# Overlapping the Fourier branch's phase and mixing work with the inverse fractional transform, by reordering all four compute engines' streams

A Trainium2 kernel in raw Bass, reviewed for correctness before it was run.

## The reference

~~~python
import numpy as np
import jax
import jax.numpy as jnp
def _softmax(x, axis=-1):
    return jax.nn.softmax(x, axis=axis)
def _gelu(x):
    return jax.nn.gelu(x, approximate=True)
def _silu(x):
    return jax.nn.silu(x)
def _sigmoid(x):
    return jax.nn.sigmoid(x)
def _layernorm(x, axis=-1, eps=1e-5):
    m = jnp.mean(x, axis=axis, keepdims=True)
    v = jnp.var(x, axis=axis, keepdims=True)
    return (x - m) / jnp.sqrt(v + eps)
def _scatter_add(tgt, idx, src, axis=0):
    return tgt.at[idx].add(src)
def _segment_sum(src, seg, n):
    return jax.ops.segment_sum(src, seg, n)
kernel_name = 'mk_conv_preact_d2_conv_nchw192_226302'
def setup_inputs(seed: int = 0):
    np.random.seed(seed)
    _w = jnp.asarray
    def _rec_inputs():
        import jax
        import jax.numpy as jnp
        _gk = jax.random.key(seed)
        x = -4.65e-05 + 0.9999 * jax.random.normal(jax.random.fold_in(_gk, 1), (16, 192, 128, 128), jnp.float32)
        return x
    x = _rec_inputs()
    def _L0_conv_setup():
        import jax, jax.numpy as jnp
        import numpy as np
        from jax import lax
        key = jax.random.key(seed)
        k1, k2, k3 = jax.random.split(key, 3)
        B, C, H, W = (16, 192, 128, 128)
        x = jax.random.normal(k1, (B, C, H, W), dtype=jnp.float32)
        fan_in = 9.0
        bound = 1.0 / np.sqrt(fan_in)
        w = jax.random.uniform(k2, (1, 1, 3, 3), jnp.float32, -bound, bound)
        b = jax.random.uniform(k3, (1,), jnp.float32, -bound, bound)
        return {'x': x, 'w': w, 'b': b}
    _L0_conv_all = _L0_conv_setup()
    _L0_conv_in = {k: v for k, v in _L0_conv_all.items() if k in ('w', 'b', )}
    del _L0_conv_all
    def _L1_conv_setup():
        import jax, jax.numpy as jnp
        import numpy as np
        import math
        C64 = jnp.complex64
        def _fftconv_full(a, kern):
            L = a.shape[-1] + kern.shape[0] - 1
            A = jnp.fft.fft(a, n=L, axis=-1)
            K = jnp.fft.fft(kern.astype(a.dtype), n=L)
            return jnp.fft.ifft(A * K, axis=-1)
        def _centered_ifft(f):
            N = f.shape[-1]
            shft = (np.arange(N) + int(np.fix(N / 2))) % N
            inv = np.argsort(shft)
            g = jnp.fft.ifft(f[..., shft], axis=-1) * math.sqrt(N)
            return g[..., inv].astype(f.dtype)
        def _sincinterp(f):
            N = f.shape[-1]
            y = jnp.zeros(f.shape[:-1] + (2 * N - 1,), f.dtype).at[..., ::2].set(f)
            kern = jnp.asarray(np.sinc(np.arange(-(2 * N - 3), 2 * N - 2) / 2.0).astype(np.complex64))
            return _fftconv_full(y, kern)[..., 2 * N - 3:4 * N - 4]
        def _frft_chirp(f, a):
            N = f.shape[-1]
            alpha = a * math.pi / 2
            tana2, sina = (math.tan(alpha / 2), math.sin(alpha))
            fi = _sincinterp(f)
            pad = jnp.zeros(f.shape[:-1] + (N - 1,), f.dtype)
            fp = jnp.concatenate([pad, fi, pad], axis=-1)
            n = np.arange(-2 * N + 2, 2 * N - 1).astype(np.float64)
            chrp = jnp.asarray(np.exp(-1j * math.pi / N * tana2 / 4 * n ** 2).astype(np.complex64))
            fp = chrp * fp
            c = math.pi / N / sina / 4
            m = np.arange(-(4 * N - 4), 4 * N - 3).astype(np.float64)
            kern = jnp.asarray(np.exp(1j * c * m ** 2).astype(np.complex64))
            ret = _fftconv_full(fp, kern)[..., 4 * N - 4:8 * N - 7] * math.sqrt(c / math.pi)
            ret = chrp * ret
            phase = np.complex64(np.exp(-1j * (1 - a) * math.pi / 4))
            return phase * ret[..., N - 1:3 * N - 2:2]
        def _frft_last(f, a):
            if a < 0.5:
                f = _centered_ifft(f)
                a = a + 1.0
            return _frft_chirp(f, a)
        def _frft2d(x, a):
            t = _frft_last(x, a)
            return jnp.swapaxes(_frft_last(jnp.swapaxes(t, -1, -2), a), -1, -2)
        def _c1x1(x, w, b=None):
            y = jnp.einsum('nchw,oc->nohw', x, w)
            return y if b is None else y + b[None, :, None, None]
        def _c3x3(x, w, b):
            y = jax.lax.conv_general_dilated(x, w, (1, 1), 'SAME', dimension_numbers=('NCHW', 'OIHW', 'NCHW'))
            return y + b[None, :, None, None]
        def _forward(x, conv1_w, mag_s_w, mag_s_b, mag_f_w, mag_f_b, mag_w, mag_b, pha_w, pha_b, conv_0_w, conv_0_b, conv_1_w, conv_1_b, conv2_w):
            angle = 0.5
            alpha = math.cos(angle * math.pi / 2)
            N, C, H, W = x.shape
            H1, W1 = (int(H * alpha), int(W * alpha))
            x1 = _c1x1(x, conv1_w)
            C1, C0 = (C // 4, C // 4 // 3)
            x_0, x_05, x_1 = (x1[:, :C0], x1[:, C0:C1 - C0], x1[:, C1 - C0:C1])
            h0, w0 = ((H - H1) // 2, (W - W1) // 2)
            mask1 = jnp.zeros((H, W), jnp.float32).at[h0:h0 + H1, w0:w0 + W1].set(1.0)
            mask2 = 1.0 - mask1
            Fre = _frft2d(x_05.astype(C64), angle)
            mag, pha = (jnp.abs(Fre), jnp.angle(Fre))
            mag_out = _c1x1(_c3x3(mag * mask1, mag_s_w, mag_s_b) * mask1 + _c1x1(mag * mask2, mag_f_w, mag_f_b) * mask2, mag_w, mag_b)
            pha_out = _c1x1(pha, pha_w, pha_b)
            Fre_out = jax.lax.complex(mag_out * jnp.cos(pha_out), mag_out * jnp.sin(pha_out))
            ifrft = jnp.abs(_frft2d(Fre_out, -angle))
            fre = jnp.fft.rfft2(x_1)
            fm, fp = (jnp.abs(fre), jnp.angle(fre))
            mo = _c1x1(fm, conv_1_w, conv_1_b)
            po = _c1x1(fp, conv_1_w, conv_1_b)
            x_1o = jnp.fft.irfft2(jax.lax.complex(mo * jnp.cos(po), mo * jnp.sin(po)), s=(H, W))
            x_0o = _c1x1(x_0, conv_0_w, conv_0_b)
            return _c1x1(jnp.concatenate([x_0o, ifrft, x_1o], axis=1), conv2_w)
        key = jax.random.key(seed)
        ks = jax.random.split(key, 16)
        N, C, H, W, Co = (4, 192, 128, 128, 192)
        C1, C0 = (C // 4, C // 4 // 3)
        Cm = C1 - 2 * C0
        s = 0.05
        r = lambda k, sh: jax.random.normal(k, sh, jnp.float32)
        return {'x': r(ks[0], (N, C, H, W)), 'conv1_w': r(ks[1], (C1, C)) * s, 'mag_s_w': r(ks[2], (Cm, Cm, 3, 3)) * s, 'mag_s_b': r(ks[3], (Cm,)) * s, 'mag_f_w': r(ks[4], (Cm, Cm)) * s, 'mag_f_b': r(ks[5], (Cm,)) * s, 'mag_w': r(ks[6], (Cm, Cm)) * s, 'mag_b': r(ks[7], (Cm,)) * s, 'pha_w': r(ks[8], (Cm, Cm)) * s, 'pha_b': r(ks[9], (Cm,)) * s, 'conv_0_w': r(ks[10], (C0, C0)) * s, 'conv_0_b': r(ks[11], (C0,)) * s, 'conv_1_w': r(ks[12], (C0, C0)) * s, 'conv_1_b': r(ks[13], (C0,)) * s, 'conv2_w': r(ks[14], (Co, C1)) * s}
    _L1_conv_all = _L1_conv_setup()
    _L1_conv_in = {k: v for k, v in _L1_conv_all.items() if k in ('conv1_w', 'mag_s_w', 'mag_s_b', 'mag_f_w', 'mag_f_b', 'mag_w', 'mag_b', 'pha_w', 'pha_b', 'conv_0_w', 'conv_0_b', 'conv_1_w', 'conv_1_b', 'conv2_w', )}
    del _L1_conv_all
    return {
        "x": x,
        "L0_conv_w": _L0_conv_in["w"],
        "L0_conv_b": _L0_conv_in["b"],
        "L1_conv_conv1_w": _L1_conv_in["conv1_w"],
        "L1_conv_mag_s_w": _L1_conv_in["mag_s_w"],
        "L1_conv_mag_s_b": _L1_conv_in["mag_s_b"],
        "L1_conv_mag_f_w": _L1_conv_in["mag_f_w"],
        "L1_conv_mag_f_b": _L1_conv_in["mag_f_b"],
        "L1_conv_mag_w": _L1_conv_in["mag_w"],
        "L1_conv_mag_b": _L1_conv_in["mag_b"],
        "L1_conv_pha_w": _L1_conv_in["pha_w"],
        "L1_conv_pha_b": _L1_conv_in["pha_b"],
        "L1_conv_conv_0_w": _L1_conv_in["conv_0_w"],
        "L1_conv_conv_0_b": _L1_conv_in["conv_0_b"],
        "L1_conv_conv_1_w": _L1_conv_in["conv_1_w"],
        "L1_conv_conv_1_b": _L1_conv_in["conv_1_b"],
        "L1_conv_conv2_w": _L1_conv_in["conv2_w"],
    }
def reference(x, L0_conv_w, L0_conv_b, L1_conv_conv1_w, L1_conv_mag_s_w, L1_conv_mag_s_b, L1_conv_mag_f_w, L1_conv_mag_f_b, L1_conv_mag_w, L1_conv_mag_b, L1_conv_pha_w, L1_conv_pha_b, L1_conv_conv_0_w, L1_conv_conv_0_b, L1_conv_conv_1_w, L1_conv_conv_1_b, L1_conv_conv2_w):
    import jax
    import jax.numpy as jnp
    def _L0_conv_ref(x, w, b):
        import jax, jax.numpy as jnp
        import numpy as np
        from jax import lax
        B, C, H, W = x.shape
        xr = x.reshape(B * C, 1, H, W)
        y = lax.conv_general_dilated(xr, w, window_strides=(1, 1), padding=((1, 1), (1, 1)), dimension_numbers=('NCHW', 'OIHW', 'NCHW'))
        y = y + b[None, :, None, None]
        return y.reshape(B, C, H, W)
    def _L1_conv_ref(x, conv1_w, mag_s_w, mag_s_b, mag_f_w, mag_f_b, mag_w, mag_b, pha_w, pha_b, conv_0_w, conv_0_b, conv_1_w, conv_1_b, conv2_w):
        import jax, jax.numpy as jnp
        import numpy as np
        import math
        C64 = jnp.complex64
        def _fftconv_full(a, kern):
            L = a.shape[-1] + kern.shape[0] - 1
            A = jnp.fft.fft(a, n=L, axis=-1)
            K = jnp.fft.fft(kern.astype(a.dtype), n=L)
            return jnp.fft.ifft(A * K, axis=-1)
        def _centered_ifft(f):
            N = f.shape[-1]
            shft = (np.arange(N) + int(np.fix(N / 2))) % N
            inv = np.argsort(shft)
            g = jnp.fft.ifft(f[..., shft], axis=-1) * math.sqrt(N)
            return g[..., inv].astype(f.dtype)
        def _sincinterp(f):
            N = f.shape[-1]
            y = jnp.zeros(f.shape[:-1] + (2 * N - 1,), f.dtype).at[..., ::2].set(f)
            kern = jnp.asarray(np.sinc(np.arange(-(2 * N - 3), 2 * N - 2) / 2.0).astype(np.complex64))
            return _fftconv_full(y, kern)[..., 2 * N - 3:4 * N - 4]
        def _frft_chirp(f, a):
            N = f.shape[-1]
            alpha = a * math.pi / 2
            tana2, sina = (math.tan(alpha / 2), math.sin(alpha))
            fi = _sincinterp(f)
            pad = jnp.zeros(f.shape[:-1] + (N - 1,), f.dtype)
            fp = jnp.concatenate([pad, fi, pad], axis=-1)
            n = np.arange(-2 * N + 2, 2 * N - 1).astype(np.float64)
            chrp = jnp.asarray(np.exp(-1j * math.pi / N * tana2 / 4 * n ** 2).astype(np.complex64))
            fp = chrp * fp
            c = math.pi / N / sina / 4
            m = np.arange(-(4 * N - 4), 4 * N - 3).astype(np.float64)
            kern = jnp.asarray(np.exp(1j * c * m ** 2).astype(np.complex64))
            ret = _fftconv_full(fp, kern)[..., 4 * N - 4:8 * N - 7] * math.sqrt(c / math.pi)
            ret = chrp * ret
            phase = np.complex64(np.exp(-1j * (1 - a) * math.pi / 4))
            return phase * ret[..., N - 1:3 * N - 2:2]
        def _frft_last(f, a):
            if a < 0.5:
                f = _centered_ifft(f)
                a = a + 1.0
            return _frft_chirp(f, a)
        def _frft2d(x, a):
            t = _frft_last(x, a)
            return jnp.swapaxes(_frft_last(jnp.swapaxes(t, -1, -2), a), -1, -2)
        def _c1x1(x, w, b=None):
            y = jnp.einsum('nchw,oc->nohw', x, w)
            return y if b is None else y + b[None, :, None, None]
        def _c3x3(x, w, b):
            y = jax.lax.conv_general_dilated(x, w, (1, 1), 'SAME', dimension_numbers=('NCHW', 'OIHW', 'NCHW'))
            return y + b[None, :, None, None]
        def _forward(x, conv1_w, mag_s_w, mag_s_b, mag_f_w, mag_f_b, mag_w, mag_b, pha_w, pha_b, conv_0_w, conv_0_b, conv_1_w, conv_1_b, conv2_w):
            angle = 0.5
            alpha = math.cos(angle * math.pi / 2)
            N, C, H, W = x.shape
            H1, W1 = (int(H * alpha), int(W * alpha))
            x1 = _c1x1(x, conv1_w)
            C1, C0 = (C // 4, C // 4 // 3)
            x_0, x_05, x_1 = (x1[:, :C0], x1[:, C0:C1 - C0], x1[:, C1 - C0:C1])
            h0, w0 = ((H - H1) // 2, (W - W1) // 2)
            mask1 = jnp.zeros((H, W), jnp.float32).at[h0:h0 + H1, w0:w0 + W1].set(1.0)
            mask2 = 1.0 - mask1
            Fre = _frft2d(x_05.astype(C64), angle)
            mag, pha = (jnp.abs(Fre), jnp.angle(Fre))
            mag_out = _c1x1(_c3x3(mag * mask1, mag_s_w, mag_s_b) * mask1 + _c1x1(mag * mask2, mag_f_w, mag_f_b) * mask2, mag_w, mag_b)
            pha_out = _c1x1(pha, pha_w, pha_b)
            Fre_out = jax.lax.complex(mag_out * jnp.cos(pha_out), mag_out * jnp.sin(pha_out))
            ifrft = jnp.abs(_frft2d(Fre_out, -angle))
            fre = jnp.fft.rfft2(x_1)
            fm, fp = (jnp.abs(fre), jnp.angle(fre))
            mo = _c1x1(fm, conv_1_w, conv_1_b)
            po = _c1x1(fp, conv_1_w, conv_1_b)
            x_1o = jnp.fft.irfft2(jax.lax.complex(mo * jnp.cos(po), mo * jnp.sin(po)), s=(H, W))
            x_0o = _c1x1(x_0, conv_0_w, conv_0_b)
            return _c1x1(jnp.concatenate([x_0o, ifrft, x_1o], axis=1), conv2_w)
        return _forward(x, conv1_w, mag_s_w, mag_s_b, mag_f_w, mag_f_b, mag_w, mag_b, pha_w, pha_b, conv_0_w, conv_0_b, conv_1_w, conv_1_b, conv2_w)
    def _gn(v, G=32, eps=1e-5):
        B_, C_, H_, W_ = v.shape
        g = v.reshape(B_, G, C_ // G, H_, W_)
        m = jnp.mean(g, axis=(2, 3, 4), keepdims=True)
        s = jnp.var(g, axis=(2, 3, 4), keepdims=True)
        return ((g - m) / jnp.sqrt(s + eps)).reshape(v.shape)
    def _ln_c(v, eps=1e-6):
        m = jnp.mean(v, axis=1, keepdims=True)
        s = jnp.var(v, axis=1, keepdims=True)
        return (v - m) / jnp.sqrt(s + eps)
    def _ln_t(v, eps=1e-5):
        m = jnp.mean(v, axis=-1, keepdims=True)
        s = jnp.var(v, axis=-1, keepdims=True)
        return (v - m) / jnp.sqrt(s + eps)
    def _to_tokens(v):
        B_, C_, H_, W_ = v.shape
        return v.reshape(B_, C_, H_ * W_).transpose(0, 2, 1)
    def _from_tokens(t, like):
        B_, C_, H_, W_ = like.shape
        return t.transpose(0, 2, 1).reshape(B_, C_, H_, W_)
    x = x + _L0_conv_ref(_gn(x), L0_conv_w, L0_conv_b)
    x = x + _L1_conv_ref(_gn(x), L1_conv_conv1_w, L1_conv_mag_s_w, L1_conv_mag_s_b, L1_conv_mag_f_w, L1_conv_mag_f_b, L1_conv_mag_w, L1_conv_mag_b, L1_conv_pha_w, L1_conv_pha_b, L1_conv_conv_0_w, L1_conv_conv_0_b, L1_conv_conv_1_w, L1_conv_conv_1_b, L1_conv_conv2_w)
    return x
_drawn_inputs = setup_inputs
def setup_inputs(seed=0):
    import zlib
    import numpy as np
    out = dict(_drawn_inputs(seed))
    spreads = {}
    factors = {'L1_conv_mag_s_w': 7.838,
     'L1_conv_mag_s_b': 8.0,
     'L1_conv_mag_f_w': 8.0,
     'L1_conv_mag_f_b': 8.0,
     'L1_conv_mag_w': 8.0,
     'L1_conv_mag_b': 8.0,
     'L1_conv_pha_w': 8.0,
     'L1_conv_pha_b': 64.0,
     'L1_conv_conv_0_b': 4.945,
     'L1_conv_conv_1_b': 64.0,
     'L1_conv_conv_1_w': 2.871}
    for name, (base, spread) in spreads.items():
        noise = np.random.default_rng([zlib.crc32(name.encode()), seed]).standard_normal(out[name].shape)
        drawn = base * np.exp(spread * noise) if base else spread * noise
        out[name] = jnp.asarray(drawn.astype(out[name].dtype))
    for name, factor in factors.items():
        out[name] = (out[name] * factor).astype(out[name].dtype)
    return out
~~~

## The kernel before

This version passed the check below.

Parts that the change does not touch are left out, as marked.

~~~python
import math
from contextlib import ExitStack
import numpy as np
import concourse.bass as bass
from concourse import mybir
N, C, H, W = 16, 192, 128, 128
G, CG = 32, 6
Q = 4
LOADS = 4
GQ, CQ = G // Q, C // Q
C1, C0 = C // 4, C // 12
HALF = C // 2
KW = W // 2 + 1
LO = (H - int(H * math.cos(math.pi / 4))) // 2
BOX = int(H * math.cos(math.pi / 4))
WB = 8
WO = WB - 2
NBOX = BOX // WO
T = 2 * (C1 + 1)
EPS = 1e-5
ROUND = 12582912.0
TWO_PI = 6.283185
# ... lines 23 to 49 left out
def constant_tables():
# ... lines 51 to 82 left out
    lane12[[C1, 2 * C1 + 1]] = np.tile(np.eye(2), (1, CG))
# ... lines 84 to 115 left out
def build(nc, x, tables, once, at, l0_w, l0_b, w1, w1_t, ws, ws_b, wf_in, wf_b, ww_t, ww_b,
          wp_t, wp_b, w0_t, w0_b, wc_t, wc_b, w2_t, out):
    f32 = mybir.dt.float32
    ALU = mybir.AluOpType
    ACT = mybir.ActivationFunctionType
    AX = mybir.AxisListType
    ctx = ExitStack()
    with ctx:
        def sb(name, shape):
            return ctx.enter_context(nc.sbuf_tensor(name, shape, f32))
        def sem(name):
            return ctx.enter_context(nc.semaphore(name))
# ... lines 128 to 130 left out
        FT = len(range(0, KW, WB)) * 128
# ... lines 132 to 136 left out
        ps = ctx.enter_context(nc.psum_tensor("ps", [128, 8, 512], f32))
# ... lines 138 to 211 left out
        S = {k: sem(k) for k in (
# ... lines 213 to 216 left out
            "plane_1", "plane_1_out", "plane_2", "plane_2_out",
            "squares", "square_sum", "magnitude", "inverse", "tangent", "arctan", "sign", "fold", "flip", "phase",
            "turned", "turned_out", "box_turned", "box_turned_out", "mag_mixed", "mixed_out",
            "box_mixed", "box_mixed_out", "whole", "fraction", "sine", "z_im", "z_re",
            "back_1", "back_1_out", "back_2", "back_squares", "back_copied",
            "abs_sum", "abs_done", "t_turned", "t_turned_act", "t_turned_dve", "final", "final_out", "link")}
        loaded = [sem(f"loaded{q}") for q in range(Q)]
        stored = [sem(f"stored{q}") for q in range(Q)]
        x_v = x.rearrange("n c h w -> n h c w")
        out_v = out.rearrange("n c h w -> n h c w")
        NW = 26
# ... lines 228 to 234 left out
        PAIRS = C0 // 2
        FIRST, COLS = (C0, 2 * C0), (W, KW)
# ... lines 237 to 246 left out
        SLICES = [(0, 0, 32), (0, 32, 64), (0, 64, 96), (0, 96, 128), (1, 0, 32), (1, 32, KW)]
        NS = len(SLICES)
# ... lines 249 to 251 left out
        UNITS = [(0, 32 * t, 4) for t in range(4)] + [(1, 0, 4), (1, 32, 4), (1, KW - WB, 1)]
        UNIT_SLICE = (0, 1, 2, 3, 4, 5, 5)
        NU = len(UNITS)
# ... lines 255 to 260 left out
        FINAL = [(0, CQ, 8), (CQ, CQ, 8), (2 * CQ, 2 * CQ, 4)]
        FINAL_UNITS = [(c, m, w, v) for c, m, w in FINAL for v in range(W // (2 * w))]
        NF = len(FINAL_UNITS)
        READY = (8, 16, 32, 32)
# ... lines 265 to 291 left out
        def _(pe):
# ... lines 293 to 330 left out
            with pe.Fori(0, N) as n:
# ... lines 332 to 383 left out
                    k, cols = u // PAIRS, COLS[u // PAIRS]
                    name = "dft_w" if k else "frft"
                    pe.wait_ge(S["plane_1_out"], n * 2 * PAIRS + u + 1)
                    if u >= 2:
                        pe.wait_ge(S["plane_2_out"], n * 2 * PAIRS + u - 1)
                    for i in range(2):
                        o = ps[:, 2 + u % 2, i * 2 * cols:(i + 1) * 2 * cols]
                        a = hop[:, u % 2, i * 256:(i + 1) * 256]
                        mm(o, a[:, 0:128], real_row(name), start=True, stop=False)
                        last = mm(o, a[:, 128:256], imag_row(name), start=False, stop=True)
                    last.then_inc(S["plane_2"], 1)
                for u in range(2 * PAIRS):
                    plane_1(u)
                    if u >= 1:
                        plane_2(u - 1)
                plane_2(2 * PAIRS - 1)
                pe.wait_ge(S["plane_2_out"], n * 2 * PAIRS + 2 * PAIRS)
                def turn_unit(j):
                    k, a, blocks = UNITS[j]
                    pe.wait_ge(S["phase"], n * NS + UNIT_SLICE[j] + 1)
                    if j >= 1:
                        pe.wait_ge(S["turned_out"], n * NU + j)
                    for m in range(2):
                        for i in range(blocks):
                            c = C0 * (a + WB * i)
                            last = turn(ps[:, 4 + m, i * 128:(i + 1) * 128], buf(k, 2 + m)[:, c:c + C0 * WB], ident)
                    last.then_inc(S["turned"], 1)
                def mix_unit(j):
                    k, a, blocks = UNITS[j]
                    pe.wait_ge(S["turned_out"], n * NU + j + 1)
                    if j >= 1:
                        pe.wait_ge(S["mixed_out"], n * NU + j)
                    for m, weights in enumerate((blk_c, blk_c) if k else (blk_f, blk_p)):
                        for i in range(blocks):
                            last = mm(ps[:, 6 + m, i * 128:(i + 1) * 128],
                                      turned_at(j, m)[:, i * 128:(i + 1) * 128], weights[:], start=True, stop=True)
                    last.then_inc(S["mag_mixed"], 1)
                def turn_box(t):
                    if t >= 2:
                        pe.wait_ge(S["box_turned_out"], n * 4 + t - 1)
                    for i, j in enumerate(range(4 * t, min(4 * t + 4, NBOX))):
                        c = C0 * (LO - 1 + WO * j)
                        last = turn(ps[:, t % 2, i * 128:(i + 1) * 128], work_r[:, 2, c:c + C0 * WB], ident)
                    last.then_inc(S["box_turned"], 1)
                def conv_box(t):
                    for i in range(5):
                        o = ps[:, 1 + t, i * C0 * WO:(i + 1) * C0 * WO]
                        for dy in range(3):
                            last = mm(o, boxed[:, 5 * t + i, dy:dy + 128], blk_s[:, dy, :],
                                      start=dy == 0, stop=dy == 2)
                    last.then_inc(S["box_mixed"], 1)
                turn_unit(0)
                turn_unit(1)
                turn_box(0)
                mix_unit(0)
                turn_unit(2)
                turn_box(1)
                turn_box(2)
                mix_unit(1)
                turn_unit(3)
                turn_box(3)
                mix_unit(2)
                turn_unit(4)
                mix_unit(3)
                pe.wait_ge(S["box_turned_out"], n * 4 + 4)
                for t in range(3):
                    conv_box(t)
                turn_unit(5)
                mix_unit(4)
                turn_unit(6)
                mix_unit(5)
                mix_unit(6)
                def back_1(u):
                    k, p = divmod(u, PAIRS)
                    cols, name = COLS[k], "idft_h" if k else "ifrft"
                    if u == 0:
                        pe.wait_ge(S["z_re"], n * NS + 4)
                        pe.wait_ge(S["z_im"], n * NS + 4)
                    if u == PAIRS:
                        pe.wait_ge(S["z_re"], n * NS + NS)
                        pe.wait_ge(S["z_im"], n * NS + NS)
                    if u >= 2:
                        pe.wait_ge(S["back_1_out"], n * 2 * PAIRS + u - 1)
                    for i in range(2):
                        o = ps[0:cols, u % 2, i * 256:(i + 1) * 256]
                        mm(o, planes_of(k, 0)[:, 2 * p + i, :], real_row(name), start=True, stop=False)
                        last = mm(o, planes_of(k, 1)[:, 2 * p + i, :], imag_row(name), start=False, stop=True)
                    last.then_inc(S["back_1"], 1)
                def back_2(u):
                    k, cols = u // PAIRS, COLS[u // PAIRS]
                    pe.wait_ge(S["back_1_out"], n * 2 * PAIRS + u + 1)
                    if u >= 2 and u - 2 < PAIRS:
                        pe.wait_ge(S["back_squares"], n * PAIRS + u - 1)
                    elif u >= 2:
                        pe.wait_ge(S["back_copied"], n * PAIRS + u - 1 - PAIRS)
                    re, im = (tab("idft_w_re", KW), tab("idft_w_im", KW)) if k else (real_row("ifrft"), imag_row("ifrft"))
                    wide = 128 if k else 256
                    for i in range(2):
                        a = hop[0:cols, u % 2, i * 256:(i + 1) * 256]
                        o = ps[:, 2 + u % 2, i * wide:(i + 1) * wide]
                        mm(o, a[:, 0:128], re, start=True, stop=False)
                        last = mm(o, a[:, 128:256], im, start=False, stop=True)
                    last.then_inc(S["back_2"], 1)
                for u in range(2 * PAIRS):
                    back_1(u)
                    if u >= 1:
                        back_2(u - 1)
                back_2(2 * PAIRS - 1)
                pe.wait_ge(S["back_copied"], n * PAIRS + PAIRS)
                pe.wait_ge(S["abs_done"], n + 1)
                for t in range(16):
                    if t >= 4:
                        pe.wait_ge(S["t_turned_act" if t % 2 == 0 else "t_turned_dve"], n * 8 + t // 2 - 1)
                    for i in range(4):
                        j = 4 * t + i
                        last = turn(ps[0:T, t % 4, i * 128:(i + 1) * 128], mix[:, 2 * j:2 * j + 2, :], ident)
                    last.then_inc(S["t_turned"], 1)
                pe.wait_ge(S["t_turned_act"], n * 8 + 8)
                pe.wait_ge(S["t_turned_dve"], n * 8 + 8)
                turned = work_r[:].rearrange("p a (b h) -> p (a b) h", h=128)
                for u, (c, m, w, v) in enumerate(FINAL_UNITS):
                    if u >= 4:
                        pe.wait_ge(S["final_out"], n * NF + u - 3)
                    for bank in range(2):
                        o = ps[:, 2 * (u % 4) + bank, 0:w * m].rearrange("p (c w) -> p c w", w=w)
                        for i in range(w // 2):
                            last = mm(o[:, :, 2 * i:2 * i + 2], turned[0:T, (2 * v + bank) * (w // 2) + i, :],
                                      blk_o[0:T, c:c + m, :], start=i == 0, stop=True, skip_group_check=True)
                    last.then_inc(S["final"], 1)
        @block.scalar
        def _(act):
            act.wait_ge(S["setup_dve"], 3)
            with act.Fori(0, N) as n:
                def centre(g):
                    nc.scalar.activation(image[:, group(g), :], image[:, group(g), :], ACT.Identity,
                                         bias=nmean0[:, g:g + 1]).then_inc(S["centred"], 1)
                def x_sd(q):
                    act.wait_ge(S["x_var"], n * Q + q + 1)
                    nc.scalar.activation(tiny[:, 0:GQ], ps[:, 5, 0:GQ], ACT.Sqrt, bias=eps_t[:]).then_inc(S["x_sd"], 1)
                x_sd(0)
                for q in range(Q):
                    act.wait_ge(S["x_rstd"], n * Q + q + 1)
                    for g in range(GQ):
                        centre(q * GQ + g)
                    if q + 1 < Q:
                        x_sd(q + 1)
                act.wait_ge(S["y_var"], n + 1)
                nc.scalar.activation(tiny[:], ps[:, 5, 0:G], ACT.Sqrt, bias=eps_t[:]).then_inc(S["y_sd"], 1)
                for b in range(32):
                    act.wait_ge(S["y_turned"], n * 32 + b + 1)
                    if b >= 4:
                        act.wait_ge(S["mixed"], n * 32 + b - 3)
                    nc.scalar.copy(work_r[0:HALF, b % 4, 0:512], ps[0:HALF, 2 + 2 * (b % 3), :]).then_inc(S["turned_a"], 1)
                act.wait_ge(S["mixed"], n * 32 + 32)
                pa = n * 2 * PAIRS
                def plane_1_out(u):
                    act.wait_ge(S["plane_1"], pa + u + 1)
                    if u >= 2:
                        act.wait_ge(S["plane_2"], pa + u - 1)
                    nc.scalar.copy(hop[:, u % 2, :], ps[:, u % 2, :]).then_inc(S["plane_1_out"], 1)
                def plane_2_out(u):
                    p = u - PAIRS
                    act.wait_ge(S["plane_2"], pa + u + 1)
                    nc.scalar.copy(re_im(1)[:, :, 2 * p:2 * p + 2, :],
                                   ps[:, 2 + u % 2, 0:4 * KW].rearrange("p (c r w) -> p r c w", c=2, r=2))\
                        .then_inc(S["plane_2_out"], 1)
                def fourier_out(i):
                    if i < PAIRS:
                        plane_1_out(PAIRS + i)
                    if i >= 1:
                        plane_2_out(PAIRS + i - 1)
                def squares(j):
                    if j == 0:
                        act.wait_ge(S["plane_2_out"], pa + PAIRS)
                    if j == 4:
                        act.wait_ge(S["plane_2_out"], pa + 2 * PAIRS)
                    nc.scalar.activation(sl(j, 2), sl(j, 0), ACT.Square)
                    nc.scalar.activation(sl(j, 3), sl(j, 1), ACT.Square).then_inc(S["squares"], 1)
                def magnitude(j):
                    act.wait_ge(S["square_sum"], n * NS + j + 1)
                    nc.scalar.activation(sl(j, 2), sl(j, 2), ACT.Sqrt)
                    nc.scalar.activation(sl(j, 3), sl(j, 0), ACT.Abs).then_inc(S["magnitude"], 1)
                def arctan(j):
                    act.wait_ge(S["tangent"], n * NS + j + 1)
                    nc.scalar.activation(sl(j, 3), sl(j, 3), ACT.Arctan).then_inc(S["arctan"], 1)
                def turned_out(j):
                    blocks = UNITS[j][2]
                    act.wait_ge(S["turned"], n * NU + j + 1)
                    nc.scalar.copy(turned_at(j, 0), ps[:, 4, 0:blocks * 128])
                    nc.scalar.mul(turned_at(j, 1), ps[:, 5, 0:blocks * 128], 2 / math.pi).then_inc(S["turned_out"], 1)
                def sine(j):
                    act.wait_ge(S["fraction"], n * NS + j + 1)
                    nc.scalar.activation(sl(j, 1), sl(j, 0), ACT.Sin, scale=TWO_PI)
                    nc.scalar.activation(sl(j, 3), sl(j, 0), ACT.Abs).then_inc(S["sine"], 1)
                    act.wait_ge(S["sine"], (n * NS + j) * 2 + 1)
                    nc.scalar.activation(sl(j, 3), sl(j, 3), ACT.Sin, scale=-TWO_PI, bias=half_pi[:]).then_inc(S["sine"], 1)
                for u in range(PAIRS):
                    plane_1_out(u)
                squares(0)
                fourier_out(0)
                squares(1)
                fourier_out(1)
                magnitude(0)
                fourier_out(2)
                squares(2)
                fourier_out(3)
                magnitude(1)
                fourier_out(4)
                squares(3)
                fourier_out(5)
                magnitude(2)
                fourier_out(6)
                magnitude(3)
                fourier_out(7)
                fourier_out(8)
                arctan(0)
                arctan(1)
                turned_out(0)
                arctan(2)
                turned_out(1)
                arctan(3)
                squares(4)
                squares(5)
                turned_out(2)
                magnitude(4)
                magnitude(5)
                turned_out(3)
                arctan(4)
                arctan(5)
                turned_out(4)
                sine(0)
                sine(1)
                turned_out(5)
                sine(2)
                sine(3)
                turned_out(6)
                sine(4)
                sine(5)
                def back_1_out(u):
                    cols = COLS[u // PAIRS]
                    act.wait_ge(S["back_1"], pa + u + 1)
                    if u >= 2:
                        act.wait_ge(S["back_2"], pa + u - 1)
                    nc.scalar.copy(hop[0:cols, u % 2, :], ps[0:cols, u % 2, :]).then_inc(S["back_1_out"], 1)
                def back_squares(u):
                    act.wait_ge(S["back_2"], pa + u + 1)
                    if u >= 2:
                        act.wait_ge(S["abs_sum"], n * PAIRS + u - 1)
                    nc.scalar.activation(hop[:, 2 + u % 2, :], ps[:, 2 + u % 2, :], ACT.Square).then_inc(S["back_squares"], 1)
                for u in range(2 * PAIRS):
                    back_1_out(u)
                    if 1 <= u <= PAIRS:
                        back_squares(u - 1)
                    if u == PAIRS + 2:
                        act.wait_ge(S["abs_sum"], n * PAIRS + PAIRS)
                        nc.scalar.activation(mix[:, :, C0:2 * C0], mix[:, :, C0:2 * C0], ACT.Sqrt).then_inc(S["abs_done"], 1)
                for t in range(0, 16, 2):
                    act.wait_ge(S["t_turned"], n * 16 + t + 1)
                    nc.scalar.copy(work_r[0:T, t // 4, 512 * (t % 4):512 * (t % 4) + 512], ps[0:T, t % 4, :])\
                        .then_inc(S["t_turned_act"], 1)
        @block.gpsimd
        def _(pool):
            pool.memset(mix[:, :, C1:C1 + 1], 1.0).then_inc(S["ones_set"], 1)
            with pool.Fori(0, N) as n:
                def square_sum(j):
                    pool.wait_ge(S["squares"], n * NS + j + 1)
                    nc.gpsimd.tensor_tensor(sl(j, 2), sl(j, 2), sl(j, 3), ALU.add).then_inc(S["square_sum"], 1)
                def tangent(j):
                    pool.wait_ge(S["inverse"], (n * NS + j) * 2 + 2)
                    nc.gpsimd.tensor_tensor(sl(j, 3), sl(j, 1), sl(j, 3), ALU.mult).then_inc(S["tangent"], 1)
                def fraction(j):
                    pool.wait_ge(S["whole"], n * NS + j + 1)
                    nc.gpsimd.tensor_tensor(sl(j, 0), sl(j, 3), sl(j, 0), ALU.subtract).then_inc(S["fraction"], 1)
                def z_im(j):
                    pool.wait_ge(S["sine"], (n * NS + j) * 2 + 2)
                    if j < 4:
                        pool.wait_ge(S["box_mixed_out"], n * 3 + 3)
                    nc.gpsimd.tensor_tensor(sl(j, 1), sl(j, 2), sl(j, 1), ALU.mult).then_inc(S["z_im"], 1)
                for j in range(4):
                    square_sum(j)
                for j in range(4):
                    tangent(j)
                square_sum(4)
                square_sum(5)
                tangent(4)
                tangent(5)
                for j in range(5):
                    fraction(j)
                for j in range(4):
                    z_im(j)
                fraction(5)
                z_im(4)
                z_im(5)
                for u in range(PAIRS):
                    pool.wait_ge(S["back_squares"], n * PAIRS + u + 1)
                    v = hop[:, 2 + u % 2, :].rearrange("p (c r w) -> p c r w", c=2, r=2)
                    nc.gpsimd.tensor_tensor(mix[:, :, C0 + 2 * u:C0 + 2 * u + 2].rearrange("p w c -> p c w"),
                                            v[:, :, 0, :], v[:, :, 1, :], ALU.add).then_inc(S["abs_sum"], 1)
        @block.vector
        def _(dve):
            v = nc.vector
            linked = [0, None, 0]
            def link(ins):
                linked[0] += 1
                ins.then_inc(S["link"], 1)
                value = linked[0]
                if linked[1] is not None:
                    value = linked[1] * LINKS + value
                dve.wait_ge(S["link"], value)
            v.memset(eps_t[:], EPS)
            v.memset(half_pi[:], math.pi / 2)
            v.memset(bias_0[:], 0.0)
            dve.wait_ge(S["weights_in"], 19 * 16)
            v.memset(boxed[:], 0.0)
            v.tensor_scalar(r_bsr, tab("average", C0), r_bs, 128.0, ALU.mult, ALU.mult)
            v.tensor_scalar(r_bfr, tab("average", C0), r_bf, 128.0, ALU.mult, ALU.mult).then_inc(S["setup_dve"], 1)
            for kx in range(3):
                link(v.tensor_scalar(band[:, kx, :], tab("band0"), wraw0[:, kx:kx + 1], None, ALU.mult))
                for ky in (1, 2):
                    link(v.scalar_tensor_tensor(band[:, kx, :], tab(f"band{ky}"), wraw0[:, 3 * ky + kx:3 * ky + kx + 1],
                                                band[:, kx, :], ALU.mult, ALU.add))
            dve.wait_ge(S["setup_pe"], 1)
            v.tensor_copy(w1t_sb[:, :, 0:C0], ps[0:HALF, 0, 0:2 * C0].rearrange("p (s o) -> p s o", s=2))
            v.tensor_copy(r_sp, ps[0:C0, 1, 0:9 * C0])
            v.tensor_copy(r_fp, ps[0:C0, 2, 0:C0])
            v.tensor_tensor(bias_s[:], ps[:, 3, 0:C0], r_bw, ALU.add)
            link(v.tensor_tensor(bias_f[:], ps[:, 4, 0:C0], r_bw, ALU.add))
            link(v.tensor_scalar(bias_in[:], bias_s[:], tab("rows")[:, 0:1], None, ALU.mult))
            v.scalar_tensor_tensor(bias_in[:], bias_f[:], tab("rows")[:, 1:2], bias_in[:], ALU.mult, ALU.add)
            v.tensor_copy(p_exp, ps[:, 6, 0:C0])
            v.tensor_copy(c_exp, ps[:, 7, 0:C0])
            v.tensor_copy(bias_c[:], r_bc)
            v.tensor_copy(bias_0[:, 0:C0], r_b0)
            v.tensor_scalar(bias_p[:], r_bp, 1 / (2 * math.pi), None, ALU.mult)
            v.tensor_scalar(bias_q[:], r_bc, 1 / (2 * math.pi), None, ALU.mult)
            link(v.tensor_tensor(blk_o[0:T], ps[0:T, 5, 0:C].rearrange("p (c w) -> p c w", w=1).broadcast_to([T, C, 2]),
                                 tab("lane2", T).rearrange("p (c w) -> p c w", c=1).broadcast_to([T, C, 2]), ALU.mult))
            v.memset(dev[:, 0:1], 0.0).then_inc(S["setup_dve"], 1)
            dve.wait_ge(S["setup_pe"], 2)
            v.tensor_copy(s_exp, ps[:, 0, 0:9 * C0])
            link(v.tensor_copy(f_exp, ps[:, 1, 0:C0]))
            def spread(dst, src, mask, w):
                return v.tensor_tensor(dst.rearrange("p (b o) -> p b o", b=w),
                                       src.rearrange("p (b o) -> p b o", b=1).broadcast_to([128, w, C0]),
                                       mask.rearrange("p (b o) -> p b o", o=1).broadcast_to([128, w, C0]), ALU.mult)
            link(spread(blk_f[:], f_exp, tab("lane"), WB))
            link(spread(blk_c[:], c_exp, tab("lane"), WB))
            link(spread(blk_p[:], p_exp, tab("lane"), WB))
            for ky in range(3):
                link(spread(blk_s[:, ky, :], s_exp[:, 3 * ky * C0:(3 * ky + 1) * C0], tab("tap0"), WO))
                for kx in (1, 2):
                    link(spread(s_tmp, s_exp[:, (3 * ky + kx) * C0:(3 * ky + kx + 1) * C0], tab(f"tap{kx}"), WO))
                    link(v.tensor_tensor(blk_s[:, ky, :], blk_s[:, ky, :], s_tmp, ALU.add))
            dve.wait_ge(S["ones_set"], 1)
            v.memset(dev[:, 0:1], 0.0).then_inc(S["setup_dve"], 1)
            LINKS = 43
            SETUP_LINKS = linked[0]
            def newton(dst, sd, var, k):
                t = newt[:, 0:k]
                link(v.reciprocal(dst, sd))
                link(v.tensor_tensor(t, dst, dst, ALU.mult))
# ... lines 745 to 747 left out
            with dve.Fori(0, N) as n:
# ... lines 749 to 839 left out
                for u in range(PAIRS):
                    dve.wait_ge(S["plane_2"], n * 2 * PAIRS + u + 1)
                    v.tensor_copy(re_im(0)[:, :, 2 * u:2 * u + 2, :],
                                  ps[:, 2 + u % 2, :].rearrange("p (c r w) -> p r c w", c=2, r=2))\
                        .then_inc(S["plane_2_out"], 1)
                def inverse(j):
                    dve.wait_ge(S["magnitude"], n * NS + j + 1)
                    v.scalar_tensor_tensor(sl(j, 3), sl(j, 2), 1e-30, sl(j, 3), ALU.max, ALU.add).then_inc(S["inverse"], 1)
                    dve.wait_ge(S["inverse"], (n * NS + j) * 2 + 1)
                    v.reciprocal(sl(j, 3), sl(j, 3)).then_inc(S["inverse"], 1)
                def phase(j):
                    dve.wait_ge(S["arctan"], n * NS + j + 1)
                    v.tensor_scalar(sl(j, 1), sl(j, 1), 0.0, 0.5, ALU.is_ge, ALU.subtract)
                    v.tensor_scalar(sl(j, 0), sl(j, 0), 0.0, 0.5, ALU.is_ge, ALU.subtract).then_inc(S["sign"], 1)
                    dve.wait_ge(S["sign"], n * NS + j + 1)
                    v.scalar_tensor_tensor(sl(j, 3), sl(j, 1), -math.pi / 2, sl(j, 3), ALU.mult, ALU.add).then_inc(S["fold"], 1)
                    dve.wait_ge(S["fold"], n * NS + j + 1)
                    v.tensor_tensor(sl(j, 3), sl(j, 3), sl(j, 0), ALU.mult).then_inc(S["flip"], 1)
                    dve.wait_ge(S["flip"], n * NS + j + 1)
                    v.scalar_tensor_tensor(sl(j, 3), sl(j, 1), math.pi / 4, sl(j, 3), ALU.mult, ALU.add).then_inc(S["phase"], 1)
                def box_out(t):
                    m = min(4, NBOX - 4 * t)
                    dve.wait_ge(S["box_turned"], n * 4 + t + 1)
                    src = ps[:, t % 2, 0:m * 128].rearrange("p (j h) -> p j h", j=m)[:, :, LO:LO + BOX]
                    dst = boxed[:, 4 * t:4 * t + m, LO + 1:LO + BOX + 1]
                    a, b = (1 if t == 0 else 0), (m - 1 if t == 3 else m)
                    if t == 0:
                        v.tensor_scalar(dst[:, 0, :], src[:, 0, :], tab("edge")[:, 0:1], None, ALU.mult)
                    if t == 3:
                        v.tensor_scalar(dst[:, m - 1, :], src[:, m - 1, :], tab("edge")[:, 1:2], None, ALU.mult)
                    v.tensor_copy(dst[:, a:b, :], src[:, a:b, :]).then_inc(S["box_turned_out"], 1)
                def mixed_out(j):
                    k, a, blocks = UNITS[j]
                    first, end = (KW - 1, KW) if blocks == 1 else (a, a + WB * blocks)
                    dve.wait_ge(S["mag_mixed"], n * NU + j + 1)
                    for m, bias in enumerate((bias_c, bias_q) if k else (bias_f, bias_p)):
                        inner = (max(first, LO), min(end, LO + BOX)) if k == 0 and m == 0 else (end, end)
                        for lo, hi, inside in ((first, inner[0], False), (*inner, True), (max(inner[1], first), end, False)):
                            if lo >= hi or (not inside and (lo, hi) == (end, end)):
                                continue
                            o = buf(k, 2 + m)[:, C0 * lo:C0 * hi].rearrange("p (w o) -> p w o", o=C0)
                            i = ps[:, 6 + m, C0 * (lo - a):C0 * (hi - a)].rearrange("p (w o) -> p w o", o=C0)
                            z = (bias_in if inside else bias)[:].rearrange("p (w o) -> p w o", w=1).broadcast_to([128, hi - lo, C0])
                            if inside:
                                last = v.scalar_tensor_tensor(o, i, tab("rows")[:, 1:2], z, ALU.mult, ALU.add)
                            else:
                                last = v.tensor_tensor(o, i, z, ALU.add)
                    last.then_inc(S["mixed_out"], 1)
                def whole(j):
                    dve.wait_ge(S["mixed_out"], n * NU + (j + 1 if j < 5 else NU))
                    v.tensor_scalar(sl(j, 0), sl(j, 3), ROUND, ROUND, ALU.add, ALU.subtract).then_inc(S["whole"], 1)
                def conv_out(t):
                    dve.wait_ge(S["box_mixed"], n * 3 + t + 1)
                    c = C0 * (LO + 30 * t)
                    o = work_r[:, 2, c:c + 480]
                    v.scalar_tensor_tensor(o, ps[:, 1 + t, 0:480], tab("rows")[:, 0:1], o, ALU.mult, ALU.add)\
                        .then_inc(S["box_mixed_out"], 1)
                def z_re(j):
                    dve.wait_ge(S["sine"], (n * NS + j) * 2 + 2)
                    if j == 0:
                        dve.wait_ge(S["box_mixed_out"], n * 3 + 3)
                    v.tensor_tensor(sl(j, 0), sl(j, 2), sl(j, 3), ALU.mult).then_inc(S["z_re"], 1)
                inverse(0)
                inverse(1)
                phase(0)
                inverse(2)
                phase(1)
                box_out(0)
                inverse(3)
                mixed_out(0)
                phase(2)
                box_out(1)
                box_out(2)
                whole(0)
                mixed_out(1)
                phase(3)
                inverse(4)
                box_out(3)
                whole(1)
                mixed_out(2)
                inverse(5)
                phase(4)
                whole(2)
                mixed_out(3)
                phase(5)
                whole(3)
                for t in range(3):
                    conv_out(t)
                mixed_out(4)
                whole(4)
                for j in range(4):
                    z_re(j)
                mixed_out(5)
                mixed_out(6)
                whole(5)
                z_re(4)
                z_re(5)
                for u in range(PAIRS, 2 * PAIRS):
                    p = u - PAIRS
                    dve.wait_ge(S["back_2"], n * 2 * PAIRS + u + 1)
                    v.tensor_copy(mix[:, :, 2 * C0 + 2 * p:2 * C0 + 2 * p + 2].rearrange("p w c -> p c w"),
                                  ps[:, 2 + u % 2, 0:256].rearrange("p (c w) -> p c w", c=2)).then_inc(S["back_copied"], 1)
                for t in range(1, 16, 2):
                    dve.wait_ge(S["t_turned"], n * 16 + t + 1)
                    v.tensor_copy(work_r[0:T, t // 4, 512 * (t % 4):512 * (t % 4) + 512], ps[0:T, t % 4, :])\
                        .then_inc(S["t_turned_dve"], 1)
                for u, (c, m, w, i) in enumerate(FINAL_UNITS):
                    dve.wait_ge(S["final"], n * NF + u + 1)
                    y = image[:, c:c + m, 2 * w * i:2 * w * (i + 1)].rearrange("p c (b w) -> p b c w", b=2)
                    o = ps[:, 2 * (u % 4):2 * (u % 4) + 2, 0:w * m].rearrange("p b (c w) -> p b c w", w=w)
                    v.tensor_tensor(y, y, o, ALU.add).then_inc(S["final_out"], 1)
            assert linked[0] - SETUP_LINKS == LINKS, linked[0] - SETUP_LINKS
def kernel(x, L0_conv_w, L0_conv_b, L1_conv_conv1_w, L1_conv_mag_s_w, L1_conv_mag_s_b, L1_conv_mag_f_w,
           L1_conv_mag_f_b, L1_conv_mag_w, L1_conv_mag_b, L1_conv_pha_w, L1_conv_pha_b, L1_conv_conv_0_w,
           L1_conv_conv_0_b, L1_conv_conv_1_w, L1_conv_conv_1_b, L1_conv_conv2_w):
    import concourse.bacc as bacc
    from concourse.bass_utils import run_bass_kernel_spmd
    tables, once, at = constant_tables()
    row = lambda a: np.ascontiguousarray(a).reshape(1, -1)
    col = lambda a: np.ascontiguousarray(a).reshape(-1, 1)
    turned = lambda a: np.ascontiguousarray(np.asarray(a).T)
    arrays = dict(
        x=np.ascontiguousarray(x), tables=tables, once=once, l0_w=row(L0_conv_w), l0_b=row(L0_conv_b),
        w1=np.ascontiguousarray(L1_conv_conv1_w), w1_t=turned(L1_conv_conv1_w),
        ws=np.ascontiguousarray(L1_conv_mag_s_w).reshape(C0, C0 * 9), ws_b=col(L1_conv_mag_s_b),
        wf_in=np.ascontiguousarray(L1_conv_mag_f_w), wf_b=col(L1_conv_mag_f_b),
        ww_t=turned(L1_conv_mag_w), ww_b=row(L1_conv_mag_b), wp_t=turned(L1_conv_pha_w), wp_b=row(L1_conv_pha_b),
        w0_t=turned(L1_conv_conv_0_w), w0_b=row(L1_conv_conv_0_b),
        wc_t=turned(L1_conv_conv_1_w), wc_b=row(L1_conv_conv_1_b), w2_t=turned(L1_conv_conv2_w))
    nc = bacc.Bacc("TRN2", target_bir_lowering=False, num_devices=1)
    nc.disable_value_cache = True
    aps = {k: nc.dram_tensor(k, a.shape, mybir.dt.float32, kind="ExternalInput").ap() for k, a in arrays.items()}
    out = nc.dram_tensor("out", arrays["x"].shape, mybir.dt.float32, kind="ExternalOutput").ap()
    build(nc, at=at, out=out, **aps)
    return run_bass_kernel_spmd(nc, [arrays], core_ids=[0]).results[0]["out"]
~~~

## The change

The Fourier branch (slices 4 and 5, units 4 to 6) used to have its turning, mixing and sine work issued ahead of the inverse transforms' steps on TensorE and ScalarE. This version starts the inverse fractional transform as soon as slices 0 to 3 are ready. The Fourier branch's remaining steps go between the first eight `back_1`/`back_2` pairs on TensorE and ScalarE, and between the `abs_sum` steps on GpSimd. VectorE runs `z_re(0..3)` ahead of the Fourier slices' steps from `inverse(5)` on, so that TensorE gets its inputs earlier and the engines idle less.

~~~diff
--- before.py
+++ after.py
@@ -442,18 +442,12 @@
                 mix_unit(1)
                 turn_unit(3)
                 turn_box(3)
                 mix_unit(2)
-                turn_unit(4)
                 mix_unit(3)
                 pe.wait_ge(S["box_turned_out"], n * 4 + 4)
                 for t in range(3):
                     conv_box(t)
-                turn_unit(5)
-                mix_unit(4)
-                turn_unit(6)
-                mix_unit(5)
-                mix_unit(6)
                 def back_1(u):
                     k, p = divmod(u, PAIRS)
                     cols, name = COLS[k], "idft_h" if k else "ifrft"
                     if u == 0:
@@ -487,8 +481,17 @@
                 for u in range(2 * PAIRS):
                     back_1(u)
                     if u >= 1:
                         back_2(u - 1)
+                    if u == 2:
+                        turn_unit(4)
+                    if u == 4:
+                        mix_unit(4)
+                        turn_unit(5)
+                        turn_unit(6)
+                    if u == 6:
+                        mix_unit(5)
+                        mix_unit(6)
                 back_2(2 * PAIRS - 1)
                 pe.wait_ge(S["back_copied"], n * PAIRS + PAIRS)
                 pe.wait_ge(S["abs_done"], n + 1)
                 for t in range(16):
@@ -607,19 +610,13 @@
                 turned_out(2)
                 magnitude(4)
                 magnitude(5)
                 turned_out(3)
-                arctan(4)
-                arctan(5)
-                turned_out(4)
                 sine(0)
                 sine(1)
-                turned_out(5)
                 sine(2)
+                arctan(4)
                 sine(3)
-                turned_out(6)
-                sine(4)
-                sine(5)
                 def back_1_out(u):
                     cols = COLS[u // PAIRS]
                     act.wait_ge(S["back_1"], pa + u + 1)
                     if u >= 2:
@@ -630,11 +627,21 @@
                     if u >= 2:
                         act.wait_ge(S["abs_sum"], n * PAIRS + u - 1)
                     nc.scalar.activation(hop[:, 2 + u % 2, :], ps[:, 2 + u % 2, :], ACT.Square).then_inc(S["back_squares"], 1)
                 for u in range(2 * PAIRS):
+                    if u == PAIRS:
+                        sine(5)
                     back_1_out(u)
                     if 1 <= u <= PAIRS:
                         back_squares(u - 1)
+                    if u == 2:
+                        arctan(5)
+                        turned_out(4)
+                    if u == 4:
+                        turned_out(5)
+                        turned_out(6)
+                    if u == 6:
+                        sine(4)
                     if u == PAIRS + 2:
                         act.wait_ge(S["abs_sum"], n * PAIRS + PAIRS)
                         nc.scalar.activation(mix[:, :, C0:2 * C0], mix[:, :, C0:2 * C0], ACT.Sqrt).then_inc(S["abs_done"], 1)
                 for t in range(0, 16, 2):
@@ -664,22 +671,24 @@
                 for j in range(4):
                     tangent(j)
                 square_sum(4)
                 square_sum(5)
+                for j in range(3):
+                    fraction(j)
                 tangent(4)
-                tangent(5)
-                for j in range(5):
-                    fraction(j)
+                fraction(3)
                 for j in range(4):
                     z_im(j)
-                fraction(5)
-                z_im(4)
-                z_im(5)
-                for u in range(PAIRS):
+                tangent(5)
+                def abs_sum(u):
                     pool.wait_ge(S["back_squares"], n * PAIRS + u + 1)
                     v = hop[:, 2 + u % 2, :].rearrange("p (c r w) -> p c r w", c=2, r=2)
                     nc.gpsimd.tensor_tensor(mix[:, :, C0 + 2 * u:C0 + 2 * u + 2].rearrange("p w c -> p c w"),
                                             v[:, :, 0, :], v[:, :, 1, :], ALU.add).then_inc(S["abs_sum"], 1)
+                for u in range(PAIRS):
+                    abs_sum(u)
+                    if u >= 4:
+                        (fraction, fraction, z_im, z_im)[u - 4](4 + u % 2)
         @block.vector
         def _(dve):
             v = nc.vector
             linked = [0, None, 0]
@@ -912,24 +921,24 @@
                 box_out(2)
                 whole(0)
                 mixed_out(1)
                 phase(3)
-                inverse(4)
                 box_out(3)
                 whole(1)
                 mixed_out(2)
-                inverse(5)
-                phase(4)
                 whole(2)
+                inverse(4)
                 mixed_out(3)
-                phase(5)
                 whole(3)
                 for t in range(3):
                     conv_out(t)
+                for j in range(4):
+                    z_re(j)
+                inverse(5)
+                phase(4)
+                phase(5)
                 mixed_out(4)
                 whole(4)
-                for j in range(4):
-                    z_re(j)
                 mixed_out(5)
                 mixed_out(6)
                 whole(5)
                 z_re(4)
~~~

## The check

The check is the build for the chip, then a run in the instruction-level simulator with its race detector on. The run must end, and the outputs must be finite and agree with the reference within bounds. The ways it can end:

A. it passes
B. a data race: two accesses to the same memory (SBUF, PSUM or DRAM) that nothing orders, a PSUM bank conflict among them
C. a semaphore race: a wait that different increments can meet, or an increment or clear that is not ordered with a wait and can change what the wait sees
D. deadlock or hang: instructions wait on each other for ever, whether the build finds the cycle, the simulator stops, or the run times out
E. NaN or inf turns up in an output or on the way
F. wrong values: finite, but they differ from the reference by more than the check allows
G. a read of memory that was never written or still holds another tile's data, or an access out of bounds
H. the build refuses the kernel: no space, an operand or instruction that the hardware rules do not allow, or a check of the builder such as low-precision accumulation
I. the chip stops the program with an error

## The review, before the run

Sizes: C0 = 16, PAIRS = 8, NS = 6, NU = 7. No semaphore formula changes. The risk is program order on four in-order streams, so that comes first.

**Order within each semaphore.** All counters still rise in index order:
- `turned` and `mag_mixed` run 0..6.
- `arctan`, `tangent` and `inverse` run 0..5.
- `sine(4)` at u = 6 precedes `sine(5)` at u = 8.
- `fraction` and `z_im` run 0..5.

Totals per trip are unchanged, so no wait is met by the wrong increment.

**Trace up to the back loop (n = 0).**
- `tangent(4)` needs `inverse(4)`, which now follows `whole(2)`. GpSimd asks for it only after `fraction(2)`. Safe.
- `arctan(4)` sits between `sine(2)` and `sine(3)`, and `tangent(4)` is issued before `fraction(3)`. Safe.
- `z_re(0..3)` and `z_im(0..3)` wait for `sine` and `box_mixed_out`, both reachable. `back_1(0)` starts.

**Trace through u = 0..7.**
- u = 2: `turn_unit(4)` needs `phase(4)`, already runnable. `arctan(5)` needs `tangent(5)`, which follows `z_im(3)`.
- u = 4: `mix_unit(4)` needs `turned_out(4)`, issued on ScalarE at u = 2. Units 5 and 6 need `phase(5)`. Both are satisfied.
- u = 6: `mix_unit(5)` and `mix_unit(6)` need `mixed_out` 5 and 6. VectorE delivers them, then `whole(5)`.
- GpSimd: `abs_sum(4)`, `fraction(4)`, `abs_sum(5)`, `fraction(5)`, `abs_sum(6)`, `z_im(4)` all become ready. `z_im` stands at 5.

**Trace at u = 8, the least trusted place.** TensorE issues `back_1(8)` before `back_2(7)`. In `back_1`, `if u == PAIRS:` waits on `pe.wait_ge(S["z_im"], n * NS + NS)`, which is 6.

The sixth increment is `z_im(5)`. GpSimd issues it at u = 7 of the new loop. There `abs_sum(u)` comes first, then `(fraction, fraction, z_im, z_im)[u - 4](4 + u % 2)`.

`abs_sum(7)` waits on `pool.wait_ge(S["back_squares"], n * PAIRS + u + 1)`, which is 8. The eighth increment is `back_squares(7)`, which waits for `back_2` to reach 8. That is `back_2(7)`, which sits behind `back_1(8)` on TensorE.

ScalarE closes a second loop: `back_squares(7)` also follows `back_1_out(8)`, which waits for `back_1` to reach 9.

So `back_1(8)` waits for `z_im(5)`, which is behind `abs_sum(7)`, which waits for `back_squares(7)`, then `back_2(7)`, which is behind `back_1(8)`. The stopped state on the first trip:
- TensorE waits for `z_im` 6 and sees 5.
- GpSimd waits for `back_squares` 8 and sees 7.
- ScalarE waits for `back_1` 9 and sees 8.
- VectorE, after `z_re(5)`, waits for `back_2` 9 and sees 7.

Nothing else increments these semaphores, so nothing breaks the cycle. The old order issued `z_im(5)` ahead of every `abs_sum`, so it had no such cycle.

**PSUM.** Turns use banks 4 and 5, mixes 6 and 7, `back_1` 0 and 1, `back_2` 2 and 3. The overlapped work shares no bank. `conv_box` banks 1 to 3 are drained before `z_re(0)`, which waits for `box_mixed_out` 3.

**SBUF.** `turn_unit(6)` reads columns 57..64, which overlap unit 5's output. It is still issued before `mix_unit(5)`, so `mixed_out(5)` comes later. `conv_out` after `mixed_out(3)` is covered by the wait in `whole(3)`.

`turned_at` is not shown. If it lay in `hop`, `turned_out(4)` would collide with `back_2(2)` before the stall. `FT` (nine blocks of 128) suggests the Fourier work buffer is widened to hold the turned blocks. In that case the branches are disjoint, and `whole`/`sine` reuse is ordered by `mixed_out`.

**Shapes, dtypes, numerics.** The arithmetic, operands and dtypes are those of the passing version. No new build refusal or uninitialised read appears.

Chances: A 3%, B 6%, C 1%, D 87%, E 0.5%, F 1%, G 0.5%, H 0.5%, I 0.5%.

Forecast: D.

## The result

The version deadlocked.

~~~text
DeadlockException: Deadlock detected!
simulate(): machine quiescent with 7 timeline(s) still parked — deadlock:
  core 0 I-5318: parked on SemWait { wait: SyncWait { sync_type: semaphore, id: 156, ant_name: Some("back_squares"), wait_mode: sem_ge_reg, wait_value: None, wait_reg: Some("Pool_tmp_5315") }, receive_overhead_ns: 35 }
  core 0 I-7273: parked on SemWait { wait: SyncWait { sync_type: semaphore, id: 155, ant_name: Some("back_2"), wait_mode: sem_ge_reg, wait_value: None, wait_reg: Some("DVE_tmp_7270") }, receive_overhead_ns: 7 }
  core 0 I-7589: parked on SemWait { wait: SyncWait { sync_type: semaphore, id: 164, ant_name: Some("final_out"), wait_mode: sem_ge_reg, wait_value: None, wait_reg: Some("SP_tmp_94") }, receive_overhead_ns: 0 }
  core 0 I-7918: parked on SemWait { wait: SyncWait { sync_type: semaphore, id: 151, ant_name: Some("z_im"), wait_mode: sem_ge_reg, wait_value: None, wait_reg: Some("PE_tmp_3010") }, receive_overhead_ns: 12 }
  core 0 I-8154: parked on SemWait { wait: SyncWait { sync_type: semaphore, id: 153, ant_name: Some("back_1"), wait_mode: sem_ge_reg, wait_value: None, wait_reg: Some("Activation_tmp_4880") }, receive_overhead_ns: 4 }
  core 0 I-8215: parked on DeviceAcquire { device: Engine { engine: Pool, component: WAIT_STAGE }, role: OTHER, parts: DeviceParts { mask: 65535, mode: 0 } }
  core 0 I-8484: parked on DeviceAcquire { device: Engine { engine: DVE, component: WAIT_STAGE }, role: OTHER, parts: DeviceParts { mask: 65535, mode: 0 } }
  Core 0: PE waits for PL, PL waits for ACT, ACT waits for PE.
  The program has branches, so an instruction said to be still to come may never run.
  Core 0: PE is stuck at I-7918 (FusedRegOps, just before kernel.py:463): z_im (Sem151) is 5 and must be >= 6. PL I-5193 (TensorTensor, kernel.py:668) adds 1 on each pass of its loop, and PL is stuck in that loop at I-5318; 5 more instructions would add to it.
  Core 0: PL is stuck at I-5318 (TensorTensor, kernel.py:685): back_squares (Sem156) is 7 and must be >= 8. ACT I-4651 (Activation, kernel.py:629) adds 1 on each pass of its loop, and ACT is stuck in that loop at I-8154; 7 more instructions would add to it.
  Core 0: ACT is stuck at I-8154 (FusedRegOps, just before kernel.py:624): back_1 (Sem153) is 8 and must be >= 9. PE I-2734 (Matmult, kernel.py:464) adds 1 on each pass of its loop, and PE is stuck in that loop at I-7918; 15 more instructions would add to it.
[cut]
~~~

## The repair

A later version passed the same check. Against the failing version:

~~~diff
--- before.py
+++ after.py
@@ -473,20 +473,22 @@
                     re, im = (tab("idft_w_re", KW), tab("idft_w_im", KW)) if k else (real_row("ifrft"), imag_row("ifrft"))
                     wide = 128 if k else 256
                     for i in range(2):
                         a = hop[0:cols, u % 2, i * 256:(i + 1) * 256]
                         o = ps[:, 2 + u % 2, i * wide:(i + 1) * wide]
                         mm(o, a[:, 0:128], re, start=True, stop=False)
                         last = mm(o, a[:, 128:256], im, start=False, stop=True)
                     last.then_inc(S["back_2"], 1)
                 for u in range(2 * PAIRS):
+                    if u == PAIRS:
+                        back_2(u - 1)
                     back_1(u)
-                    if u >= 1:
+                    if u >= 1 and u != PAIRS:
                         back_2(u - 1)
                     if u == 2:
                         turn_unit(4)
                     if u == 4:
                         mix_unit(4)
                         turn_unit(5)
                         turn_unit(6)
                     if u == 6:
                         mix_unit(5)
@@ -623,21 +625,22 @@
                         act.wait_ge(S["back_2"], pa + u - 1)
                     nc.scalar.copy(hop[0:cols, u % 2, :], ps[0:cols, u % 2, :]).then_inc(S["back_1_out"], 1)
                 def back_squares(u):
                     act.wait_ge(S["back_2"], pa + u + 1)
                     if u >= 2:
                         act.wait_ge(S["abs_sum"], n * PAIRS + u - 1)
                     nc.scalar.activation(hop[:, 2 + u % 2, :], ps[:, 2 + u % 2, :], ACT.Square).then_inc(S["back_squares"], 1)
                 for u in range(2 * PAIRS):
                     if u == PAIRS:
+                        back_squares(u - 1)
                         sine(5)
                     back_1_out(u)
-                    if 1 <= u <= PAIRS:
+                    if 1 <= u < PAIRS:
                         back_squares(u - 1)
                     if u == 2:
                         arctan(5)
                         turned_out(4)
                     if u == 4:
                         turned_out(5)
                         turned_out(6)
                     if u == 6:
                         sine(4)
~~~

## Which parts matter

Each of these was run through the same check:

- only the part of the repair at lines 482 to 483 (from `back_1(u)`) of the failing version: deadlocked, as before
- only the part of the repair at lines 632 to 634 (from `sine(5)`) of the failing version: deadlocked, as before

## Why

The fault is a cycle of waits across three in-order instruction streams, closed on the first trip at u = 8 (PAIRS = 8, NS = 6).

**Code order on each engine:**
- **TensorE.** The loop body runs `back_1(u)` and then `back_2(u - 1)`. So `back_1(8)` stands ahead of `back_2(7)`. Inside `back_1(8)`, the branch `if u == PAIRS:` waits on `pe.wait_ge(S["z_im"], n * NS + NS)`, which is 6.
- **GpSimd.** The new loop runs `abs_sum(u)` and then `(fraction, fraction, z_im, z_im)[u - 4](4 + u % 2)`. At u = 7, `abs_sum(7)` stands ahead of `z_im(5)`, the sixth `z_im` increment. `abs_sum(7)` waits for `back_squares` to reach 8.
- **ScalarE.** At u = 8 the order is `sine(5)`, `back_1_out(8)`, `back_squares(7)`. `back_1_out(8)` waits for `back_1` to reach 9.

**How the message comes about:**
1. `back_1(8)` needs `z_im(5)`, so TensorE stops at "z_im (Sem151) is 5 and must be >= 6".
2. `z_im(5)` is behind `abs_sum(7)`, so GpSimd stops at "back_squares (Sem156) is 7 and must be >= 8".
3. The eighth `back_squares` is behind `back_1_out(8)`, so ScalarE stops at "back_1 (Sem153) is 8 and must be >= 9".
4. The ninth `back_1` is the one TensorE is stuck in. The tool gives the same ring: "PE waits for PL, PL waits for ACT, ACT waits for PE."

A second ring lies behind the first. `back_squares(7)` also waits for `back_2` to reach 8, and `back_2(7)` is behind `back_1(8)` on TensorE.

VectorE parked on `back_2` fits its copy loop after `z_re(5)`, which needs 9. The `final_out` waiter is downstream of all this. Both are bystanders.

In the version before, GpSimd issued `z_im(5)` ahead of every `abs_sum`, so `back_1(8)` did not depend on `back_squares(7)`. The change put `z_im(5)` behind `abs_sum(7)` and left `back_1(8)` ahead of `back_2(7)` on TensorE and `back_1_out(8)` ahead of `back_squares(7)` on ScalarE.

**The repair** has two hunks, and the runs show that neither alone is enough:
- **TensorE hunk.** It issues `back_2(7)` ahead of `back_1(8)`. Alone it breaks only the second ring. ScalarE still holds `back_squares(7)` behind `back_1_out(8)`.
- **ScalarE hunk.** It issues `back_squares(7)` ahead of `sine(5)` and `back_1_out(8)`. Alone it breaks only the first ring. `back_squares(7)` then waits for `back_2(7)`, which is still behind `back_1(8)`.

With both hunks, the waits of `back_2(7)` (`back_1_out` 8, `back_squares` 6) and of `back_squares(7)` (`back_2` 8, `abs_sum` 6) are met by earlier work. `abs_sum(7)` and `sine(5)` follow, then `z_im(5)` and `z_re(5)`, and `back_1(8)` starts.

This is a cure. No wait was removed or lowered, and every semaphore keeps its number and order of increments. `u != PAIRS` and `u < PAIRS` only stop the moved calls from being issued twice.

The moved `turn_unit`, `mix_unit` and `arctan` calls, the VectorE order and the earlier GpSimd moves are kept by the later version that passed, so the check found no fault in them.

By the code, issuing `z_im(5)` ahead of `abs_sum(7)` on GpSimd would also break both rings, since `sine(5)` precedes `back_1_out(8)`. That is not run. The evidence also does not settle whether `back_squares(7)` must precede `sine(5)`. The code needs it only ahead of `back_1_out(8)`.

## On a chip

It would hang on the chip as well. The Trainium skill, "Trainium Architecture — The Big Picture", says each engine runs its own instruction stream and synchronises only through semaphores, and "Debugging Trainium Hangs" in the same skill lists an unsatisfiable set of semaphore waits as a cause of hangs. This rests on those pages and on the waits in the code; no chip run is shown.

## The review in hindsight

The review named the cause and the letter. The deciding step was to take the special wait at the branch boundary, `if u == PAIRS:`, with its value of 6, and ask which instruction makes the sixth `z_im` increment and what stands ahead of it. That led to `abs_sum(7)` and `back_squares(7)`, and from there back to TensorE.

Its predicted stopped state agrees with the tool for `z_im` (5 against 6), `back_squares` (7 against 8) and `back_1` (8 against 9). The fourth, VectorE on `back_2`, is confirmed as a parked wait, but its values are not printed.

The review also saw that ScalarE "closes a second loop". The part runs bear that out, since reordering either engine alone still deadlocked. It put the ring through `back_2(7)` first, while the ring the tool reports is the one through `back_1_out(8)`. That is a matter of presentation, not an error.

It left one doubt open, whether `turned_at` might lie in `hop`. The repaired version keeps those moves and passed with the race detector on, so no such collision was found.

## What to carry to other kernels

When work is moved into a software-pipelined loop, find the iteration with a wait the others lack, such as the switch from one branch to the next. For that wait, name the instruction that makes the last increment, list what stands ahead of it in its own engine's stream, and follow those waits back to the first engine. A loop that issues, on one in-order engine, stage one of u ahead of stage two of u - 1 cannot let stage one of u depend on the results of stage two of u - 1. When a cycle is found, look for a second one through the neighbouring engine: here reordering one engine alone still deadlocked.
